# Recurrent image layer with residual, normalisation, convolution and four-direction selective scan

A Trainium2 kernel in raw Bass, and a series of changes to it. Each change is traced through the code, then its result is given.

Each engine runs its own instruction stream, and counted semaphores order the streams. A recurrent phase walks the 196 tokens two per loop trip, and a second phase takes the 32 images as 16 pairs through projection, normalisation and a nine-tap convolution, spilling `x1`, `z` and `xc` to DRAM. The last phase runs four directions of 12 groups per pair: ACT makes `decays`, the DVE runs `m1`, `scan` and `m3` on a ring of three buffers, and the PE runs `spread` into PSUM banks 0 to 3 and `reduce` into banks 4 and 5. Beside those groups the engines prepare the next direction through `bc_proj`, `read_bc`, `small_parts` and `softplus`, and finish the previous pair through `mean`, `var`, `out_proj` and `residual`. The sync engine reloads the spilled data for each pair and stores `o_sb`.

## The inputs

The reference program's inputs, by name, type and shape:

~~~text
x: float32 [32, 14, 14, 384]
L0_conv_Wx: float32 [1152, 384]
L0_conv_bx: float32 [1152]
L0_conv_Wh: float32 [1152, 384]
L0_conv_bh: float32 [1152]
L0_conv_Wp: float32 [384, 384]
L1_conv_in_proj_w: float32 [384, 384]
L1_conv_conv_w: float32 [192, 1, 3, 3]
L1_conv_conv_b: float32 [192]
L1_conv_x_proj_w: float32 [4, 56, 192]
L1_conv_dt_projs_w: float32 [4, 192, 24]
L1_conv_dt_projs_b: float32 [4, 192]
L1_conv_A_logs: float32 [768, 16]
L1_conv_Ds: float32 [768]
L1_conv_out_norm_g: float32 [192]
L1_conv_out_norm_b: float32 [192]
L1_conv_out_proj_w: float32 [384, 192]
~~~

## The kernel

This version passes the check below. Parts that the changes do not touch are left out, as marked.

~~~python
from contextlib import ExitStack
import concourse.bass as bass
from concourse import mybir
F32 = mybir.dt.float32
BF16 = mybir.dt.bfloat16
ALU = mybir.AluOpType
ACT = mybir.ActivationFunctionType
B, H, W, C = 32, 14, 14, 384
T = H * W
KC = C // 128
NJ = 4
CJ = C // NJ
SEQ = KC * B
G3 = 3 * CJ
GN = 12
PAIRS = B // 2
DI = C // 2
N = 16
R = 24
K4 = 4
T2 = 2 * T
TC = 3 * T
GRP = 12
GC = 4 * T
RING = 3
EPS = 1e-5
A_LOG_MAX = 88.72
SMALL = 0.022
P_CW, P_CB, P_DTB, P_AL, P_DS, P_G, P_B = 0, 9, 10, 14, 78, 82, 83
NP = 84
def build(nc, x_seq, x_pair, wx, wh, bx, bh, wp, win, par, xproj, dtproj, wout, out):
    x1_dram = nc.dram_tensor("x1_dram", [PAIRS, 128, KC * T2], F32)
    z_dram = nc.dram_tensor("z_dram", [PAIRS, 128, TC], F32)
    xc_dram = nc.dram_tensor("xc_dram", [PAIRS + 1, 128, TC], F32)
    with ExitStack() as ctx:
        def sb(name, shape, dt=F32):
            return ctx.enter_context(nc.sbuf_tensor(name, shape, dt))
        def sem(name):
            return ctx.enter_context(nc.semaphore(name))
# ... lines 40 to 45 left out
        par2 = sb("par2", [128, NP])
        gavg = sb("gavg", [128, KC, C])
        bias_parts = sb("bias_parts", [96, NJ, 4 * CJ], BF16)
        ones_bf = sb("ones_bf", [96, 32], BF16)
        ident = sb("ident", [128, 128])
        sel = sb("sel", [96, N, 3, 128], BF16)
        bc_w = sb("bc_w", [128, K4, 2, 3, 128])
        dt_w = sb("dt_w", [128, K4, 3, 128])
        wout01 = sb("wout01", [128, C])
        wout2 = sb("wout2", [128, 2, C])
        avg = sb("avg", [128, 6, 128])
        a01 = sb("a01", [128, K4 * N])
        a2 = sb("a2", [128, K4 * N])
        abias01 = sb("abias01", [128, K4 * N])
        abias2 = sb("abias2", [128, K4 * N])
        dsum01 = sb("dsum01", [128, 1])
        dsum2 = sb("dsum2", [128, 1])
        neg_half = sb("neg_half", [128, SEQ])
        stats = sb("stats", [128, SEQ, 4, 3])
# ... lines 65 to 88 left out
        ps = ctx.enter_context(nc.psum_tensor("ps", [128, 8, 512], F32))
# ... lines 90 to 92 left out
        def carve(cols, shape=None):
            a = arena[:, used[0]:used[0] + cols]
            used[0] += cols
            return a
# ... lines 97 to 133 left out
        convs = ((pad01, conv01_out, 2 * H + 1, par01, s["conv01_step"]), (pad2, conv2_out, H, par2, s["conv2_step"]))
        def conv_taps(eng, i, taps):
            for tap in taps:
                for pad, conv, rows, table, step in convs:
                    win_ = pad[:, tap // 3:tap // 3 + rows, tap % 3:tap % 3 + W]
                    dst = conv[:, 0:rows, :]
                    wv = table[:, P_CW + tap:P_CW + tap + 1]
                    if tap == 0:
                        ins = eng.tensor_scalar(dst, win_, wv, table[:, P_CB:P_CB + 1], ALU.mult, ALU.add)
                    else:
                        eng.wait_ge(step, i * 9 + tap)
                        ins = eng.scalar_tensor_tensor(dst, win_, wv, dst, ALU.mult, ALU.add)
                    ins.then_inc(step, 1)
        def two_images(rows):
            return rows.rearrange("p (b r) w -> p b r w", b=2)[:, :, 0:H, :]
        def group_aps(g):
# ... lines 150 to 153 left out
            return (lambda a: a[:, T2:TC].unsqueeze(1).unsqueeze(1).broadcast_to([128, 2, 2, T]),
                    lambda bank: ps[:, bank:bank + 2, 0:T2].rearrange("p m (q t) -> p m q t", q=2),
                    lambda a: a.rearrange("p (m q t) -> p m q t", m=2, q=2))
        def ring_of(k, g):
            return (k * GRP + g) % RING, da[k // 2][(k % 2 * GRP + g) % RING]
        block = ctx.enter_context(nc.Block())
        NWL = 22
        HALF = T // 2
        @block.sync
        def _(sp):
            loads = [
                (wx_sb[:, :, :, :], wx), (wh_sb[:, :, :, :], wh), (wp_sb[:, :, :], wp), (win_sb[:, :, :], win),
                (par01[:, :], par[0:128, :]), (par2[0:64, :], par[128:DI, :]), (par2[64:128, :], par[128:DI, :]),
                (wout01[:, :], wout[0:128, :]), (wout2[0:64, 0, :], wout[128:DI, :]), (wout2[64:128, 1, :], wout[128:DI, :]),
            ]
            stage = x1[:, :, :].rearrange("p a b -> p (a b)")
            n56 = K4 * (R + 2 * N)
            loads += [(stage[:, 0:n56], xproj[0:128, :]), (stage[0:64, n56:2 * n56], xproj[128:DI, :]),
                      (stage[64:128, n56:2 * n56], xproj[128:DI, :])]
            for dst, src in loads:
                sp.dma_start(dst, src).then_inc(s["wload"], 16)
            sp.wait_ge(s["staging_clear"], 3)
            sp.dma_start(dt_w[96:96 + R, :, 0, :], dtproj[:, :, 0:128]).then_inc(s["wload"], 16)
            sp.dma_start(dt_w[96:96 + R, :, 1, 0:64], dtproj[:, :, 128:DI]).then_inc(s["wload"], 16)
            sp.dma_start(dt_w[96:96 + R, :, 2, 64:128], dtproj[:, :, 128:DI]).then_inc(s["wload"], 16)
            for q in range(3):
                sp.dma_start(x_in[32 * q:32 * q + 1, :, :].rearrange("p a b -> p (a b)")[:, 0:NJ * G3],
# ... lines 181 to 189 left out
            def spill_b(i):
                sp.wait_ge(s["z_ready"], i * 2 + 2)
                sp.dma_start(dram(z_dram, i), z_out[:, :]).then_inc(s["z_spilled"], 16)
                sp.wait_ge(s["xc_ready"], i * 2 + 2)
                sp.dma_start(dram(xc_dram, i), xc_out[:, :]).then_inc(s["xc_spilled"], 16)
            def spill_a(i):
                sp.wait_ge(s["x1_ready"], i + 1)
                sp.wait_ge(s["x1_spilled"], i * 16)
                sp.dma_start(dram(x1_dram, i), flat(x1)).then_inc(s["x1_spilled"], 16)
# ... lines 199 to 213 left out
            def fin_loads(i):
                sp.dma_start(xc_fin, dram(xc_dram, i)).then_inc(s["fin_x"], 16)
                sp.dma_start(z_fin, dram(z_dram, i)).then_inc(s["fin_z"], 16)
                sp.dma_start(flat(x1), dram(x1_dram, i)).then_inc(s["fin_x1"], 16)
            def next_x(i):
                sp.wait_ge(s["du_ready"], i * 4 + 4)
                sp.dma_start(xc, dram(xc_dram, i + 1)).then_inc(s["xc_loaded"], 16)
            def store(i):
                sp.wait_ge(s["o_ready"], i * 3 + 3)
                sp.dma_start(dram(out, i), o_sb.rearrange("p a b -> p (a b)")).then_inc(s["out_stored"], 16)
            fin_loads(0)
            next_x(0)
            with sp.Fori(1, PAIRS) as i:
                store(i - 1)
                sp.wait_ge(s["fin_x"], i * 16)
                sp.wait_ge(s["fin_z"], i * 16)
                sp.wait_ge(s["fin_x1"], i * 16)
                fin_loads(i)
                next_x(i)
            store(PAIRS - 1)
            sp.wait_ge(s["out_stored"], 16 * PAIRS)
        @block.gpsimd
        def _(pool):
            pool.memset(dt_w[:, :, :, :], 0.0).then_inc(s["staging_clear"], 1)
# ... lines 238 to 278 left out
            def tok(t):
                return arena[:, bass.ds(t * SEQ, SEQ)] if not isinstance(t, int) else arena[:, t * SEQ:(t + 1) * SEQ]
            def keep(t, p):
                pool.wait_ge(s["h_ready"], t + 2)
                pool.tensor_copy(tok(t), h_t[:, p, :]).then_inc(s["hist_done"], 1)
# ... lines 284 to 292 left out
            def rstd_c(i):
                pool.wait_ge(s["gn_step"], i * 8 + 7)
                pool.tensor_tensor(grstd[:, 0:6], gsum[:, 0:6], neg_half[:, 0:6], ALU.pow).then_inc(s["rstd_ready"], 1)
# ... lines 296 to 299 left out
            def small_parts(st, b):
                pool.wait_ge(s["xdbl_ready"], 2 * st + 2)
                pool.tensor_tensor(resid[0:96, :], xdbl[0:96, :], bcs[b][0:96, :], ALU.subtract).then_inc(s["resid_ready"], 1)
                pool.wait_ge(s["mid_ready"], 2 * st + 2)
                pool.tensor_tensor(bcs[b][64:96, :], resid[64:96, :], midt[64:96, :], ALU.subtract).then_inc(s["parts_ready"], 1)
            def deltas(st, k, b, first=False):
                pool.wait_ge(s["parts_ready"], st + 1)
                pool.wait_ge(s["soft_step"], 3 * st + 3)
                pool.tensor_tensor(poly, poly, soft, ALU.mult).then_inc(s["series_step"], 1)
# ... lines 309 to 317 left out
                if not first:
                    pool.wait_ge(s["da_ready"], (st - 1) * GRP)
                pool.tensor_tensor(delta[b], lnp, relu, ALU.add).then_inc(s["delta_ready"], 1)
                pool.wait_ge(s["delta_ready"], st + 1)
                if not first:
                    pool.wait_ge(s["m1_done"], (st - 1) * GRP)
                pool.tensor_tensor(du[b], delta[b], xt if k % 2 else xc, ALU.mult).then_inc(s["du_ready"], 1)
            pool.wait_ge(s["xc_loaded"], 16)
            small_parts(0, 0)
            deltas(0, 0, 0, True)
            def pair(i):
                for k in range(K4):
                    st = i * K4 + (k + 1)
                    small_parts(st, (k + 1) % 2)
                    deltas(st, (k + 1) % K4, (k + 1) % 2)
# ... lines 333 to 336 left out
        def _(dve):
            dve.memset(ones_bf[:, :], 1.0).then_inc(s["const_ready"], 1)
            dve.memset(h_nat[:, :], 0.0).then_inc(s["const_ready"], 1)
            dve.memset(h_t[:, 1, :], 0.0).then_inc(s["h_ready"], 1)
            dve.memset(bc_w[:, :, :, :, :], 0.0).then_inc(s["bcw_step"], 1)
            dve.memset(avg[:, :, :], 0.0).then_inc(s["avg_ready"], 1)
            dve.wait_ge(s["avg_ready"], 1)
            dve.memset(avg[:, 0, :], 1.0 / DI).then_inc(s["avg_ready"], 1)
            dve.memset(avg[0:64, 1, :], 1.0 / DI).then_inc(s["avg_ready"], 1)
            dve.memset(avg[64:128, 2, :], 1.0 / DI).then_inc(s["avg_ready"], 1)
            dve.memset(avg[0:64, 3, 0:64], 1.0 / DI).then_inc(s["avg_ready"], 1)
            dve.memset(avg[64:128, 3, 64:128], 1.0 / DI).then_inc(s["avg_ready"], 1)
            dve.memset(wout2[64:128, 0, :], 0.0).then_inc(s["avg_ready"], 1)
            dve.memset(wout2[0:64, 1, :], 0.0).then_inc(s["avg_ready"], 1)
            dve.memset(avg[:, 4, 0:64], 1.0 / DI).then_inc(s["avg_ready"], 1)
            dve.memset(avg[:, 5, 64:128], 1.0 / DI).then_inc(s["avg_ready"], 1)
            dve.wait_ge(s["wload"], 16 * NWL)
            dve.wait_ge(s["bcw_step"], 1)
            stage = x1[:, :, :].rearrange("p a b -> p (a b)")
            n56 = K4 * (R + 2 * N)
            for rows, tile, img, col in ((slice(0, 128), 0, 0, 0), (slice(0, 128), 1, 1, 0),
                                         (slice(0, 64), 2, 0, n56), (slice(64, 128), 2, 1, n56)):
                src = stage[rows, col:col + n56].rearrange("p (k m) -> p k m", k=K4)
# ... lines 360 to 385 left out
            for src, dst, bias in ((par01, a01, abias01), (par2, a2, abias2)):
                src = src[:, P_AL:P_AL + K4 * N]
                dve.tensor_scalar(dst[:, :], src, A_LOG_MAX, None, ALU.min).then_inc(s["a_capped"], 1)
                dve.tensor_scalar(bias[:, :], src, A_LOG_MAX, -1e30, ALU.is_gt, ALU.mult).then_inc(s["a_capped"], 1)
            dve.tensor_reduce(dsum01[:, :], par01[:, P_DS:P_DS + K4], mybir.AxisListType.X, ALU.add).then_inc(s["avg_ready"], 1)
            dve.tensor_reduce(dsum2[:, :], par2[:, P_DS:P_DS + K4], mybir.AxisListType.X, ALU.add).then_inc(s["avg_ready"], 1)
            dve.wait_ge(s["a_exp"], 2)
            dve.tensor_scalar(a01[:, :], a01[:, :], -1.0, None, ALU.mult).then_inc(s["a_capped"], 1)
            dve.tensor_scalar(a2[:, :], a2[:, :], -1.0, None, ALU.mult).then_inc(s["a_capped"], 1)
            dve.wait_ge(s["a_capped"], 6)
            for dst, bias in ((a01, abias01), (a2, abias2)):
                dve.scalar_tensor_tensor(dst[:, :], bias[:, :], 0.0, dst[:, :], ALU.is_equal, ALU.mult).then_inc(s["avg_ready"], 1)
            for h in range(2):
                dve.wait_ge(s[f"xload{h}"], 16)
# ... lines 400 to 417 left out
            dve.wait_ge(s["a_g2"], 1)
            dve.tensor_scalar(gsum[:, :], ps[:, 3, 0:SEQ], 1.0 / T, EPS, ALU.mult, ALU.add).then_inc(s["a_gn"], 1)
            def step(t, p, first=False):
                dve.wait_ge(s["sig_ready"], t + 1)
                dve.tensor_tensor(rh[:, :], rz[:, 0:CJ], ps[:, p, G3:4 * CJ], ALU.mult).then_inc(s["rh_ready"], 1)
                dve.wait_ge(s["rh_ready"], t + 1)
                dve.tensor_tensor(cand_pre[:, :], rh[:, :], ps[:, p, 0:CJ], ALU.add).then_inc(s["pre_ready"], 1)
                dve.tensor_tensor(zh[:, :], rz[:, CJ:2 * CJ], h_nat[:, :], ALU.mult).then_inc(s["zh_ready"], 1)
                dve.tensor_scalar(omz[:, :], rz[:, CJ:2 * CJ], -1.0, 1.0, ALU.mult, ALU.add).then_inc(s["omz_ready"], 1)
                dve.wait_ge(s["omz_ready"], t + 1)
                dve.wait_ge(s["tanh_ready"], t + 1)
                dve.tensor_tensor(blend[:, :], omz[:, :], cand[:, :], ALU.mult).then_inc(s["blend_ready"], 1)
                dve.wait_ge(s["blend_ready"], t + 1)
                dve.wait_ge(s["zh_ready"], t + 1)
                dve.tensor_tensor(h_nat[:, :], blend[:, :], zh[:, :], ALU.add).then_inc(s["hnat_ready"], 1)
                dve.wait_ge(s["hnat_ready"], t + 1)
                if not first:
                    dve.wait_ge(s["hist_done"], t - 1)
                dve.transpose(h_t[:, p, :], h_nat[:, :]).then_inc(s["h_ready"], 1)
            dve.wait_ge(s["const_ready"], 2)
            step(0, 0, True)
            step(1, 1, True)
            with dve.Fori(1, T // 2) as i:
                for p in range(2):
                    step(i * 2 + p, p)
# ... lines 443 to 445 left out
            def add_and_stats(i, first=False):
                dve.wait_ge(s["yproj_ready"], i + 1)
                dve.wait_ge(s["xin_ready"], i * 16 + 16)
                if not first:
                    dve.wait_ge(s["x1_spilled"], i * 16)
                    dve.wait_ge(s["xhat_ready"], i * 6)
                dve.tensor_tensor(x1[:, :, :], x_in[:, :, :], ps[:, 0:3, 0:T2], ALU.add).then_inc(s["x1_ready"], 1)
                dve.wait_ge(s["x1_ready"], i + 1)
                for kc in range(KC):
                    for b in range(2):
                        dve.bn_stats(st6[:, 2 * kc + b, :, :].rearrange("p a b -> p (a b)"),
                                     x1[:, kc, b * T:(b + 1) * T]).then_inc(s["stats_ready"], 1)
                dve.wait_ge(s["stats_ready"], i * 6 + 6)
                dve.tensor_tensor(gsum[:, 0:6], mean2[:, :, 0], mean2[:, :, 1], ALU.add).then_inc(s["gn_step"], 1)
            def deviations(i):
                dve.wait_ge(s["g1_ready"], i + 1)
                dve.tensor_scalar(gmean[:, 0:6], ps[:, 6, 0:6], 0.5, None, ALU.mult).then_inc(s["gn_step"], 1)
                dve.wait_ge(s["gn_step"], i * 8 + 2)
                dve.tensor_tensor(dv, mean2, gmean[:, 0:6].unsqueeze(2).broadcast_to([128, 6, 2]), ALU.subtract
                                  ).then_inc(s["gn_step"], 1)
                dve.wait_ge(s["gn_step"], i * 8 + 3)
                dve.tensor_tensor(dv, dv, dv, ALU.mult).then_inc(s["gn_step"], 1)
                dve.wait_ge(s["gn_step"], i * 8 + 4)
                dve.scalar_tensor_tensor(dv, dv, float(T // 2), st6[:, :, :, 2], ALU.mult, ALU.add).then_inc(s["gn_step"], 1)
                dve.wait_ge(s["gn_step"], i * 8 + 5)
                dve.tensor_tensor(gsum[:, 0:6], dv[:, :, 0], dv[:, :, 1], ALU.add).then_inc(s["gn_step"], 1)
            def variance(i):
                dve.wait_ge(s["g2_ready"], i + 1)
                dve.tensor_scalar(gsum[:, 0:6], ps[:, 7, 0:6], 1.0 / T, EPS, ALU.mult, ALU.add).then_inc(s["gn_step"], 1)
            def normalise(i, first=False):
                dve.wait_ge(s["rstd_ready"], i + 1)
                dve.scalar_tensor_tensor(gmean[:, 0:6], gmean[:, 0:6], -1.0, grstd[:, 0:6], ALU.mult, ALU.mult
                                         ).then_inc(s["gn_step"], 1)
                dve.wait_ge(s["gn_step"], i * 8 + 8)
                if not first:
                    dve.wait_ge(s["inproj_ready"], i + 0)
                for c in range(6):
                    v = (slice(None), c // 2, slice(c % 2 * T, c % 2 * T + T))
                    dve.tensor_scalar(xhat[v], x1[v], grstd[:, c:c + 1], gmean[:, c:c + 1], ALU.mult, ALU.add
                                      ).then_inc(s["xhat_ready"], 1)
            def convolve(i, taps):
                if taps[0] == 0:
                    dve.wait_ge(s["pad_ready"], i * 2 + 2)
                    dve.wait_ge(s["xc_ready"], i * 2)
                conv_taps(dve, i, taps)
            add_and_stats(0, True)
            deviations(0)
            variance(0)
            normalise(0, True)
            with dve.Fori(1, PAIRS) as i:
                add_and_stats(i)
                convolve(i - 1, range(0, 4))
                deviations(i)
                convolve(i - 1, range(4, 7))
                variance(i)
                convolve(i - 1, range(7, 9))
                normalise(i)
            convolve(PAIRS - 1, range(9))
            dve.wait_ge(s["inproj_ready"], PAIRS)
            for q in range(RING):
                for d in range(2):
                    z0 = da[d][q].rearrange("p (r t) -> p r t", t=T)
                    dve.memset(z0[:, :, 0:1] if d == 0 else z0[:, :, T - 1:T], 0.0).then_inc(s["d_zero"], 1)
            dve.wait_ge(s["d_zero"], 2 * RING)
            def m1(i, k, g, G, b, first=False):
                dux, bank, view = group_aps(g)
                q, _ = ring_of(k, g)
                if g == 0:
                    dve.wait_ge(s["du_ready"], i * K4 + (k + 1))
                dve.wait_ge(s["bb_ready"], G + 1)
                if not first:
                    dve.wait_ge(s["red_done"], G - (RING - 1))
                dve.tensor_tensor(view(hb[q]), dux(du[b]), bank(0), ALU.mult).then_inc(s["m1_done"], 1)
            def scan(k, g, G):
                q, dec = ring_of(k, g)
                dve.wait_ge(s["m1_done"], G + 1)
                dve.wait_ge(s["da_ready"], G + 1)
                st = hb[q]
# ... lines 524 to 528 left out
            def m3(k, g, G):
                _, bank, view = group_aps(g)
                q, _ = ring_of(k, g)
                dve.wait_ge(s["scan_done"], G + 1)
                dve.wait_ge(s["cb_ready"], G + 1)
                dve.tensor_tensor(view(hb[q]), view(hb[q]), bank(2), ALU.mult).then_inc(s["m3_done"], 1)
            def drain(i):
                dve.wait_ge(s["red_done"], (i + 1) * (K4 * GRP))
                dve.wait_ge(s["fin_x"], i * 16 + 16)
                dve.scalar_tensor_tensor(ysb[:, 0:T2], xc_fin[:, 0:T2], dsum01[:, 0:1], ps[:, 4, 0:T2], ALU.mult, ALU.add
# ... lines 539 to 541 left out
            def centre(i):
                dve.wait_ge(s["mean_ready"], i + 1)
                dve.tensor_tensor(yc[:, 0:T2], ysb[:, 0:T2], ps[:, 6, 0:T2], ALU.subtract).then_inc(s["yc_ready"], 1)
                dve.tensor_tensor(yc[:, T2:TC], ysb[:, T2:TC], ps[:, 7, 0:T], ALU.subtract).then_inc(s["yc_ready"], 1)
            def gate(i):
                dve.wait_ge(s["rstd2_step"], i * 3 + 3)
                dve.wait_ge(s["fin_z"], i * 16 + 16)
                for lo, hi, table in ((0, T2, par01), (T2, TC, par2)):
                    dve.scalar_tensor_tensor(yc[:, lo:hi], yc[:, lo:hi], table[:, P_G:P_G + 1], ysq[:, lo:hi],
                                             ALU.mult, ALU.mult).then_inc(s["norm_step"], 1)
                dve.wait_ge(s["norm_step"], i * 2 + 2)
                for lo, hi, table in ((0, T2, par01), (T2, TC, par2)):
                    dve.scalar_tensor_tensor(yc[:, lo:hi], yc[:, lo:hi], table[:, P_B:P_B + 1], z_fin[:, lo:hi],
                                             ALU.add, ALU.mult).then_inc(s["gated"], 1)
            def residual(i, oc):
                dve.wait_ge(s["oproj_ready"], i * 3 + (oc + 1))
                dve.wait_ge(s["fin_x1"], i * 16 + 16)
                if oc == 0:
                    dve.wait_ge(s["out_stored"], i * 16)
                dve.tensor_tensor(o_sb[:, oc, :], x1[:, oc, :], ps[:, 6 + oc % 2, 0:T2], ALU.add).then_inc(s["o_ready"], 1)
            def choose(st):
                dve.wait_ge(s["series_step"], 4 * st + 4)
                dve.scalar_tensor_tensor(poly, soft, SMALL, poly, ALU.is_lt, ALU.mult).then_inc(s["choice_ready"], 1)
            def pair(i, head):
                for k in range(K4):
                    for g in range(GRP):
                        G = i * (K4 * GRP) + (k * GRP + g)
                        scan(k, g, G)
                        k2, g2 = (k, g + 1) if g + 1 < GRP else (k + 1, 0)
                        if k2 < K4:
                            m1(i, k2, g2, G + 1, k2 % 2, head and k2 * GRP + g2 < RING)
                        else:
                            m1_next(i, G + 1)
                        m3(k, g, G)
                        if g == (10 if k == 0 else 7):
                            choose(i * K4 + (k + 1))
                        if not head:
                            if (k, g) == (0, 0):
                                drain(i - 1)
                            if (k, g) == (0, 2):
                                centre(i - 1)
                            if (k, g) == (0, 5):
                                gate(i - 1)
                            if (k, g) == (0, 10):
                                residual(i - 1, 0)
                            if (k, g) == (0, 11):
                                residual(i - 1, 1)
                            if (k, g) == (1, 1):
                                residual(i - 1, 2)
            def m1_next(i, G):
                dux, bank, view = group_aps(0)
                dve.wait_ge(s["du_ready"], i * K4 + (K4 + 1))
                dve.wait_ge(s["bb_ready"], G + 1)
                dve.wait_ge(s["red_done"], G - (RING - 1))
                dve.tensor_tensor(view(hb[0]), dux(du[0]), bank(0), ALU.mult).then_inc(s["m1_done"], 1)
            choose(0)
            m1(0, 0, 0, 0, 0, True)
# ... lines 599 to 607 left out
        def _(act):
# ... lines 609 to 612 left out
            def step(t, p):
                act.wait_ge(s["gates_ready"], t + 1)
                act.activation(rz[:, :], ps[:, p, CJ:G3], ACT.Sigmoid).then_inc(s["sig_ready"], 1)
                act.wait_ge(s["pre_ready"], t + 1)
                act.activation(cand[:, :], cand_pre[:, :], ACT.Tanh).then_inc(s["tanh_ready"], 1)
            with act.Fori(0, T // 2) as i:
                for p in range(2):
# ... lines 620 to 634 left out
            def conv_silu(i, first=False):
                if not first:
                    act.wait_ge(s["xc_spilled"], i * 16)
                act.wait_ge(s["conv2_step"], i * 9 + 9)
                act.activation(xc_out[:, T2:TC], conv2_out[:, :, :].rearrange("p h w -> p (h w)"), ACT.Silu).then_inc(s["xc_ready"], 1)
                act.wait_ge(s["conv01_step"], i * 9 + 9)
                act.activation(xc_out[:, 0:T2].rearrange("p (b h w) -> p b h w", b=2, h=H), two_images(conv01_out[:, :, :]), ACT.Silu).then_inc(s["xc_ready"], 1)
            act.wait_ge(s["pad_zero"], 2)
            act.preload_act_table_set("silu_and_others")
# ... lines 644 to 650 left out
            def turn(i):
                act.wait_ge(s["xc_loaded"], i * 16 + 16)
                act.activation(xt.rearrange("p (r w h) -> p r h w", r=3, w=W),
                               xc.rearrange("p (r h w) -> p r h w", r=3, h=H), ACT.Copy).then_inc(s["xt_ready"], 1)
            def read_bc(st, b, first=False):
                act.wait_ge(s["bc_ready"], st + 1)
                if not first:
                    act.wait_ge(s["dt_ready"], st + 0)
                    act.wait_ge(s["parts_ready"], st + 0)
                    act.wait_ge(s["cb_ready"], (st - 1) * GRP)
                act.activation(xdbl[:, :], ps[:, 6, 0:T2], ACT.Copy).then_inc(s["xdbl_ready"], 1)
                act.activation(bcs[b][0:96, :], ps[0:96, 6, 0:T2], ACT.Copy).then_inc(s["xdbl_ready"], 1)
            def mid_parts(st, b):
                act.wait_ge(s["resid_ready"], st + 1)
                act.activation(bcs[b][32:64, :], resid[32:64, :], ACT.Copy).then_inc(s["mid_ready"], 1)
                act.activation(midt[64:96, :], resid[64:96, :], ACT.Copy).then_inc(s["mid_ready"], 1)
            def softplus(st, k, first=False):
                act.wait_ge(s["dt_ready"], st + 1)
                if not first:
                    act.wait_ge(s["delta_ready"], st + 0)
                for lo, hi, bank, table in ((0, T2, 7, par01), (T2, TC, 6, par2)):
                    bias = table[:, P_DTB + k:P_DTB + k + 1]
                    act.activation(soft[:, lo:hi], ps[:, bank, 0:hi - lo], ACT.Abs, bias=bias).then_inc(s["dt_read"], 1)
                    act.activation(relu[:, lo:hi], ps[:, bank, 0:hi - lo], ACT.Relu, bias=bias).then_inc(s["dt_read"], 1)
                act.wait_ge(s["dt_read"], 4 * st + 4)
                act.activation(soft, soft, ACT.Exp, scale=-1.0).then_inc(s["soft_step"], 1)
                act.wait_ge(s["soft_step"], 3 * st + 1)
                act.activation(lnp, soft, ACT.Ln, bias=1.0).then_inc(s["soft_step"], 1)
                act.activation(poly, soft, ACT.Copy, scale=1.0 / 3.0, bias=-0.5).then_inc(s["soft_step"], 1)
            def decays(i, k, g, G, b, first=False):
                _, dec = ring_of(k, g)
                r = dec.rearrange("p (r t) -> p r t", t=T)
                lo = 1 if k < 2 else 0
                if g == 0:
                    act.wait_ge(s["delta_ready"], i * K4 + (k + 1))
                if not first:
                    act.wait_ge(s["scan_done"], G - (RING - 1))
                if g < 8:
                    src = delta[b][:, 0:T2].rearrange("p (r t) -> p r t", r=2)[:, :, lo:lo + T - 1]
                    for m in range(2):
                        n = 2 * g + m
                        ins = act.activation(r[:, 2 * m:2 * m + 2, lo:lo + T - 1], src, ACT.Exp,
                                             scale=a01[:, k * N + n:k * N + n + 1], bias=abias01[:, k * N + n:k * N + n + 1])
                else:
                    for m in range(4):
                        n = 4 * (g - 8) + m
                        ins = act.activation(r[:, m, lo:lo + T - 1], delta[b][:, T2 + lo:T2 + lo + T - 1], ACT.Exp,
                                             scale=a2[:, k * N + n:k * N + n + 1], bias=abias2[:, k * N + n:k * N + n + 1])
                ins.then_inc(s["da_ready"], 1)
            def square(i):
                act.wait_ge(s["yc_ready"], i * 2 + 2)
                act.activation(ysq, yc, ACT.Square).then_inc(s["ysq_ready"], 1)
            def rstd(i):
                act.wait_ge(s["var_ready"], i + 1)
                act.activation(ysq[:, 0:T2], ps[:, 6, 0:T2], ACT.Ln, bias=EPS
                               ).then_inc(s["rstd2_step"], 1)
                act.activation(ysq[:, T2:TC], ps[:, 7, 0:T], ACT.Ln, bias=EPS).then_inc(s["rstd2_step"], 1)
                act.wait_ge(s["rstd2_step"], i * 3 + 2)
                act.activation(ysq, ysq, ACT.Exp, scale=-0.5).then_inc(s["rstd2_step"], 1)
            def pair(i, head):
                for k in range(K4):
                    st = i * K4 + (k + 1)
                    kn, b = (k + 1) % K4, (k + 1) % 2
                    slots = (5, 6, 8) if k == 0 else (3, 4, 5)
                    for g in range(GRP):
                        decays(i, k, g, i * (K4 * GRP) + (k * GRP + g), k % 2, head and k * GRP + g < RING)
                        if k == 0 and not head:
                            if g == 4:
                                square(i - 1)
                            if g == 5:
                                rstd(i - 1)
                        if g == slots[0]:
                            read_bc(st, b)
                        if g == slots[1]:
                            mid_parts(st, b)
                        if g == slots[2]:
                            softplus(st, kn)
                        if k == 3 and g == 9:
                            turn(i + 1)
            turn(0)
            read_bc(0, 0, True)
            mid_parts(0, 0)
            softplus(0, 0, True)
            act.wait_ge(s["avg_ready"], 14)
            act.wait_ge(s["d_zero"], 2 * RING)
            pair(0, True)
            with act.Fori(1, PAIRS) as i:
                pair(i, False)
            square(PAIRS - 1)
            rstd(PAIRS - 1)
        @block.tensor
        def _(pe):
            def group_average(src, bank, cols, done):
                for oc in range(KC):
                    ks = [k for k in range(KC) if abs(k - oc) < 2]
                    for k in ks:
                        mm = pe.matmul(ps[:, bank, oc * cols:(oc + 1) * cols], gavg[:, k, oc * 128:(oc + 1) * 128],
                                       src[:, k * cols:(k + 1) * cols], start=(k == ks[0]), stop=(k == ks[-1]))
                mm.then_inc(done, 1)
            pe.wait_ge(s["gavg_step"], 3)
            pe.wait_ge(s["a_gn"], 1)
# ... lines 752 to 754 left out
            def x_part(p):
# ... lines 756 to 758 left out
                for k in range(KC):
                    for j in range(NJ):
                        mm = pe.matmul(ps[32 * j:32 * j + 32, p, 0:G3], x_cur[:, p, 32 * k:32 * k + 32],
                                       wx_sb[:, k, j, :], start=False, stop=False)
                mm.then_inc(s["xpart_done"], 1)
            def h_part(p):
                for k in range(KC):
                    for j in range(NJ):
                        mm = pe.matmul(ps[32 * j:32 * j + 32, p, CJ:4 * CJ], h_t[:, 1 - p, 32 * k:32 * k + 32],
                                       wh_sb[:, k, j, :], start=False, stop=(k == KC - 1))
                mm.then_inc(s["gates_ready"], 1)
            pe.wait_ge(s["wload"], 16 * NWL)
            pe.wait_ge(s["bias_step"], 5)
# ... lines 772 to 785 left out
            def y_proj(i, first=False):
                if not first:
                    pe.wait_ge(s["x1_ready"], i + 0)
                for oc in range(KC):
                    for k in range(KC):
                        col = i * 2 + k * 32
                        rhs = seq[:, :, col:col + 2] if isinstance(i, int) else seq[:, :, bass.ds(col, 2)]
                        mm = pe.matmul(ps[:, oc, 0:T2].rearrange("p (b t) -> p b t", b=2), wp_sb[:, k, oc * 128:(oc + 1) * 128],
                                       rhs.rearrange("p t b -> p b t"), start=(k == 0), stop=(k == KC - 1))
                mm.then_inc(s["yproj_ready"], 1)
            def in_proj(i, first=False):
                pe.wait_ge(s["xhat_ready"], i * 6 + 6)
# ... lines 798 to 803 left out
                for col, lo in ((0, 128), (T, DI + 128)):
                    for k in range(KC):
                        for b in range(2):
                            mm = pe.matmul(ps[64 * b:64 * b + 64, 4, col:col + T], win_sb[:, k, lo:lo + 64],
                                           xhat[:, k, b * T:(b + 1) * T], start=(k == 0), stop=(k == KC - 1))
                mm.then_inc(s["inproj_ready"], 1)
            def norm_sums(i):
                pe.wait_ge(s["gn_step"], i * 8 + 1)
# ... lines 812 to 825 left out
            def bc_proj(i, k, st, first=False):
                x = xt if k % 2 else xc
                pe.wait_ge(s["xc_loaded"], i * 16 + 16)
                if k % 2:
                    pe.wait_ge(s["xt_ready"], i + 1)
                if not first:
                    pe.wait_ge(s["dt_read"], 4 * st)
                for bc in range(2):
                    for tile in range(3):
                        mm = pe.matmul(ps[:, 6, bc * T:(bc + 1) * T], bc_w[:, k, bc, tile, :], x[:, tile * T:(tile + 1) * T],
                                       start=(tile == 0), stop=(tile == 2))
                mm.then_inc(s["bc_ready"], 1)
            def dt_proj(k, st):
                pe.wait_ge(s["xdbl_ready"], 2 * st + 2)
                pe.matmul(ps[:, 7, 0:T2], dt_w[:, k, 0, :], xdbl[:, :], start=True, stop=True)
                pe.matmul(ps[:, 6, 0:T], dt_w[:, k, 1, :], xdbl[:, 0:T], start=True, stop=False)
                pe.matmul(ps[:, 6, 0:T], dt_w[:, k, 2, :], xdbl[:, T:T2], start=False, stop=True).then_inc(s["dt_ready"], 1)
            def spread(g, part, bank, b, done):
                rhs = bcs[b][0:96, part * T:(part + 1) * T]
                for m in range(4):
                    n, kind = (2 * g + m // 2, m % 2) if g < 8 else (4 * (g - 8) + m, 2)
                    mm = pe.matmul(ps[:, bank + m // 2, m % 2 * T:m % 2 * T + T], sel[:, n, kind, :], rhs, start=True, stop=True)
                mm.then_inc(done, 1)
            def reduce(k, g, G, start, stop):
                q, _ = ring_of(k, g)
                runs = 2 if g < 8 else 4
                pe.wait_ge(s["m3_done"], G + 1)
                for m in range(runs):
                    cols = GC // runs
                    bank = 4 if g < 8 else 5
                    src = hb[q][:, m * cols:(m + 1) * cols]
                    dst = ps[:, bank, 0:cols]
                    if k % 2:
                        src = src.rearrange("p (r w h) -> p r h w", w=W, h=H)
                        dst = dst.rearrange("p (r h w) -> p r h w", h=H, w=W)
                    mm = pe.matmul(dst, ident[:, :], src, start=(start and m == 0), stop=(stop and m == runs - 1))
                mm.then_inc(s["red_done"], 1)
            def first_of_pair(k, g):
                return k == 0 and g in (0, 8)
            def last_of_pair(k, g):
                return k == K4 - 1 and g in (7, GRP - 1)
# ... lines 867 to 873 left out
            def mean(i):
                pe.wait_ge(s["y_drained"], i * 2 + 2)
                pe.wait_ge(s["dt_read"], (i + 1) * 16 + 4)
                averages(i, ysb, s["mean_ready"])
            def var(i):
                pe.wait_ge(s["ysq_ready"], i + 1)
                averages(i, ysq, s["var_ready"])
            def out_proj(i, oc):
                bank = 6 + oc % 2
                pe.wait_ge(s["gated"], i * 2 + 2)
                if oc == 2:
                    pe.wait_ge(s["o_ready"], i * 3 + 1)
                c = slice(oc * 128, (oc + 1) * 128)
                pe.matmul(ps[:, bank, 0:T2], wout01[:, c], yc[:, 0:T2], start=True, stop=False)
                for b in range(2):
                    mm = pe.matmul(ps[:, bank, b * T:(b + 1) * T], wout2[:, b, c],
                                   yc[:, T2:TC], start=False, stop=(b == 1))
                mm.then_inc(s["oproj_ready"], 1)
            def pair(i, head):
                for k in range(K4):
                    st = i * K4 + (k + 1)
                    inext, kn = (i, k + 1) if k + 1 < K4 else (i + 1, 0)
                    s1, s2 = (4, 6) if k == 0 else (2, 3)
                    for g in range(GRP):
                        G = i * (K4 * GRP) + (k * GRP + g)
                        if g == 0:
                            pe.wait_ge(s["parts_ready"], st)
                        if not (head and k == 0 and g == 0):
                            pe.wait_ge(s["m1_done"], G + 0)
                        spread(g, 0, 0, k % 2, s["bb_ready"])
                        if not (head and k == 0 and g == 0):
                            pe.wait_ge(s["m3_done"], G + 0)
                        spread(g, 1, 2, k % 2, s["cb_ready"])
                        if (k, g) != (0, 0):
                            kp, gp = (k, g - 1) if g else (k - 1, GRP - 1)
                            if (kp, gp) == (0, 0) and not head:
                                pe.wait_ge(s["y_drained"], i * 2)
                            reduce(kp, gp, G - 1, first_of_pair(kp, gp), last_of_pair(kp, gp))
                        elif not head:
                            reduce(K4 - 1, GRP - 1, G - 1, False, True)
                        if k == 0 and not head:
                            if g == 1:
                                mean(i - 1)
                            if g == 3:
                                var(i - 1)
                            if g >= 9:
                                if g == 9:
                                    pe.wait_ge(s["dt_read"], 4 * st + 4)
                                out_proj(i - 1, g - 9)
                        if g == s1:
                            if k == 0 and not head:
                                pe.wait_ge(s["rstd2_step"], i * 3)
                            if k == 1 and not head:
                                pe.wait_ge(s["o_ready"], i * 3)
                            bc_proj(inext, kn, st)
                        if g == s2:
                            dt_proj(kn, st)
            pe.wait_ge(s["bcw_step"], 13)
            pe.wait_ge(s["sel_step"], 13)
            pe.wait_ge(s["ident_ready"], 1)
            pe.wait_ge(s["z_ready"], 2 * PAIRS)
            pe.wait_ge(s["pad_ready"], 2 * PAIRS)
            pe.wait_ge(s["gn_step"], 8 * PAIRS)
            pe.wait_ge(s["avg_ready"], 14)
            bc_proj(0, 0, 0, True)
            dt_proj(0, 0)
            pair(0, True)
            with pe.Fori(1, PAIRS) as i:
                pair(i, False)
            pe.wait_ge(s["parts_ready"], PAIRS * K4 + 1)
            pe.wait_ge(s["m1_done"], PAIRS * K4 * GRP)
            spread(0, 0, 0, 0, s["bb_ready"])
            reduce(K4 - 1, GRP - 1, PAIRS * K4 * GRP - 1, False, True)
            mean(PAIRS - 1)
            var(PAIRS - 1)
            for oc in range(KC):
                if oc == 0:
                    pe.wait_ge(s["rstd2_step"], 3 * PAIRS)
                out_proj(PAIRS - 1, oc)
def dram(t, i):
    return t[i] if isinstance(i, int) else t[bass.ds(i, 1), :, :].rearrange("o p c -> (o p) c")
def flat(t):
    return t[:, :, :].rearrange("p a b -> p (a b)")
def kernel(**inputs):
    import numpy as np
    import concourse.bacc as bacc
    from concourse.bass_utils import run_bass_kernel_spmd as run
# ... lines 961 to 982 left out
    for name, v in lay.items():
        v = np.ascontiguousarray(v)
        arrays[name] = v
        args.append(nc.dram_tensor(name, v.shape, mybir.dt.from_np(v.dtype), kind="ExternalInput").ap())
    args.append(nc.dram_tensor("out_0", (PAIRS, 128, KC * T2), F32, kind="ExternalOutput").ap())
# ... lines 988 to 992 left out
~~~

## The check

Each version is built for the chip and then run in the instruction-level simulator with its race detector on. The run must end, and the outputs must be finite and agree with the reference within bounds. A version can fail by a data race (a PSUM bank conflict among them), a semaphore race, a deadlock, NaN or inf, wrong values, a read of memory that it has not written, or a refusal by the build. The simulator fills memory that was never written with NaN and refuses most reads of bytes that still belong to an earlier tile.

## Change 1, to the kernel above

~~~diff
--- before.py
+++ after.py
@@ -52,7 +52,7 @@
         bc_w = sb("bc_w", [128, K4, 2, 3, 128])
         dt_w = sb("dt_w", [128, K4, 3, 128])
         wout01 = sb("wout01", [128, C])
-        wout2 = sb("wout2", [128, 2, C])
+        wout2 = sb("wout2", [128, C])
         avg = sb("avg", [128, 6, 128])
         a01 = sb("a01", [128, K4 * N])
         a2 = sb("a2", [128, K4 * N])
@@ -164,7 +164,7 @@
             loads = [
                 (wx_sb[:, :, :, :], wx), (wh_sb[:, :, :, :], wh), (wp_sb[:, :, :], wp), (win_sb[:, :, :], win),
                 (par01[:, :], par[0:128, :]), (par2[0:64, :], par[128:DI, :]), (par2[64:128, :], par[128:DI, :]),
-                (wout01[:, :], wout[0:128, :]), (wout2[0:64, 0, :], wout[128:DI, :]), (wout2[64:128, 1, :], wout[128:DI, :]),
+                (wout01[:, :], wout[0:128, :]), (wout2[0:64, :], wout[128:DI, :]), (wout2[64:128, :], wout[128:DI, :]),
             ]
             stage = x1[:, :, :].rearrange("p a b -> p (a b)")
             n56 = K4 * (R + 2 * N)
@@ -346,8 +346,6 @@
             dve.memset(avg[64:128, 2, :], 1.0 / DI).then_inc(s["avg_ready"], 1)
             dve.memset(avg[0:64, 3, 0:64], 1.0 / DI).then_inc(s["avg_ready"], 1)
             dve.memset(avg[64:128, 3, 64:128], 1.0 / DI).then_inc(s["avg_ready"], 1)
-            dve.memset(wout2[64:128, 0, :], 0.0).then_inc(s["avg_ready"], 1)
-            dve.memset(wout2[0:64, 1, :], 0.0).then_inc(s["avg_ready"], 1)
             dve.memset(avg[:, 4, 0:64], 1.0 / DI).then_inc(s["avg_ready"], 1)
             dve.memset(avg[:, 5, 64:128], 1.0 / DI).then_inc(s["avg_ready"], 1)
             dve.wait_ge(s["wload"], 16 * NWL)
@@ -731,7 +729,7 @@
             read_bc(0, 0, True)
             mid_parts(0, 0)
             softplus(0, 0, True)
-            act.wait_ge(s["avg_ready"], 14)
+            act.wait_ge(s["avg_ready"], 12)
             act.wait_ge(s["d_zero"], 2 * RING)
             pair(0, True)
             with act.Fori(1, PAIRS) as i:
@@ -886,8 +884,8 @@
                 c = slice(oc * 128, (oc + 1) * 128)
                 pe.matmul(ps[:, bank, 0:T2], wout01[:, c], yc[:, 0:T2], start=True, stop=False)
                 for b in range(2):
-                    mm = pe.matmul(ps[:, bank, b * T:(b + 1) * T], wout2[:, b, c],
-                                   yc[:, T2:TC], start=False, stop=(b == 1))
+                    mm = pe.matmul(ps[:, bank, b * T:(b + 1) * T], wout2[64 * b:64 * b + 64, c],
+                                   yc[64 * b:64 * b + 64, T2:TC], start=False, stop=(b == 1))
                 mm.then_inc(s["oproj_ready"], 1)
             def pair(i, head):
                 for k in range(K4):
@@ -934,7 +932,7 @@
             pe.wait_ge(s["z_ready"], 2 * PAIRS)
             pe.wait_ge(s["pad_ready"], 2 * PAIRS)
             pe.wait_ge(s["gn_step"], 8 * PAIRS)
-            pe.wait_ge(s["avg_ready"], 14)
+            pe.wait_ge(s["avg_ready"], 12)
             bc_proj(0, 0, 0, True)
             dt_proj(0, 0)
             pair(0, True)
~~~

`wout2` becomes one `[128, C]` buffer without zero halves, `out_proj` contracts 64 partitions per image, and the two `avg_ready` thresholds become 12. Two things are to be checked: whether the two 64-row matmuls of `out_proj` add each image's product to its own columns of a bank they share, and whether 12 is the count `avg_ready` reaches only after the last write to `a01` and `a2`.

`out_proj` first runs a 128-row matmul with `start=True` over columns `0:T2`. Then `b = 0` takes rows 0 to 63 into columns 0 to 195, and `b = 1` takes rows 64 to 127 into columns 196 to 391, both with `start=False`. Executed one after the other, each would add its image's product to its own columns.

The two stationary operands start at SBUF partitions 0 and 64, so they sit in different row tiles of the PE array. Each has 128 weight columns, so both write partitions 0 to 127 of bank `6 + oc % 2`, and no wait stands between them. The Trainium skill's page "PSUM — Partial Sum Buffer" says that different row tiles may not access one bank at the same time, that software must order them, and that four or more fp32 columns per matmul raise the collision error. Here there are 196. Disjoint columns do not separate them.

For `avg_ready`, eight `avg` memsets, two `dsum` reductions and the writes of `a01` and `a2` make 12, so that threshold holds. The first `out_proj(i - 1, 0)` already puts two unordered writes into bank 6.

Verdict: it fails with a data race.

Result: the version failed with a data race.

~~~text
PsumBankConflict: PSUM bank conflict (core 0): PE WRITE(ps) and the earlier PE WRITE(ps) both use PSUM bank 6, partitions 0-31, and nothing orders them: the earlier instruction is PE instruction #6838 and engine PE is only synchronized with PE instructions through #6828. PSUM collision: two Tensor Engine matmuls from different row tiles (stationary operands at SBUF partitions 0 and 64, tiling mode 64x128) write the same PSUM bank quadrant (partitions 0-127 and 0-127) without ordering. The PE array runs different row tiles of one tiling mode concurrently; on trn2 this is NRT error 1004 (PSUM_COLLISION) at 4 or more fp32 columns per matmul and silently wrong sums at 1-2 columns. Order the two with a semaphore wait, or put them on different banks. (neuron-cc's scheduler fences such pairs, in a pass concourse does not run; Tile serializes the accesses to each PSUM bank.)
[cut]
~~~

## Change 2, to the kernel above

~~~diff
--- before.py
+++ after.py
@@ -556,8 +556,6 @@
             def residual(i, oc):
                 dve.wait_ge(s["oproj_ready"], i * 3 + (oc + 1))
                 dve.wait_ge(s["fin_x1"], i * 16 + 16)
-                if oc == 0:
-                    dve.wait_ge(s["out_stored"], i * 16)
                 dve.tensor_tensor(o_sb[:, oc, :], x1[:, oc, :], ps[:, 6 + oc % 2, 0:T2], ALU.add).then_inc(s["o_ready"], 1)
             def choose(st):
                 dve.wait_ge(s["series_step"], 4 * st + 4)
~~~

`residual` no longer waits on `out_stored` before its first write of a pair into `o_sb`. Two things are to be checked: whether the DMA of `store(i - 1)` has finished reading `o_sb` before `residual(i, 0)` writes it, by an order that the remaining wait on `fin_x1` supplies, and whether `out_stored` still counts correctly with only the final wait on `16 * PAIRS`.

On the sync engine, `store(i - 1)` issues its DMA out of `o_sb`, and `fin_loads(i)` follows on the same queue. Both the store and the load of `flat(x1)` have 128 partitions on each side, so each is split over all 16 DMA engines and uses the same 16 rings. The Trainium skill's page "DMA: Bandwidth & Descriptors" states that, within one queue of one engine, when a later descriptor completes an earlier one has finished reading, though not writing.

`residual(i, 0)` waits for `fin_x1` at `i * 16 + 16`. Load `i + 1` cannot be issued before `store(i)`, which needs `o_ready` at `i * 3 + 3`, so only loads 0 to `i` can have posted and every engine's share of load `i` must have completed. Each engine has then finished reading `o_sb` for `store(i - 1)`. The DVE's overwrite needs only that read to be over.

The store's write to `out` may still be in flight, but each pair has its own rows. Sixteen stores post 16 each, so the final wait on `16 * PAIRS`, 256, is met only when all have landed.

Verdict: it passes the check.

Result: the version passed the check.

## Change 3, to the kernel above

This one passes the check and is taken as given; a later change starts from it.

~~~diff
--- before.py
+++ after.py
@@ -483,10 +483,11 @@
                     v = (slice(None), c // 2, slice(c % 2 * T, c % 2 * T + T))
                     dve.tensor_scalar(xhat[v], x1[v], grstd[:, c:c + 1], gmean[:, c:c + 1], ALU.mult, ALU.add
                                       ).then_inc(s["xhat_ready"], 1)
-            def convolve(i, taps):
+            def convolve(i, taps, first=False):
                 if taps[0] == 0:
                     dve.wait_ge(s["pad_ready"], i * 2 + 2)
-                    dve.wait_ge(s["xc_ready"], i * 2)
+                    if not first:
+                        dve.wait_ge(s["xc_ready"], i * 2)
                 conv_taps(dve, i, taps)
             add_and_stats(0, True)
             deviations(0)
~~~

## Change 4, on top of change 3

~~~diff
--- before.py
+++ after.py
@@ -424,8 +424,8 @@
                 dve.tensor_tensor(cand_pre[:, :], rh[:, :], ps[:, p, 0:CJ], ALU.add).then_inc(s["pre_ready"], 1)
                 dve.tensor_tensor(zh[:, :], rz[:, CJ:2 * CJ], h_nat[:, :], ALU.mult).then_inc(s["zh_ready"], 1)
                 dve.tensor_scalar(omz[:, :], rz[:, CJ:2 * CJ], -1.0, 1.0, ALU.mult, ALU.add).then_inc(s["omz_ready"], 1)
+                dve.wait_ge(s["tanh_ready"], t + 1)
                 dve.wait_ge(s["omz_ready"], t + 1)
-                dve.wait_ge(s["tanh_ready"], t + 1)
                 dve.tensor_tensor(blend[:, :], omz[:, :], cand[:, :], ALU.mult).then_inc(s["blend_ready"], 1)
                 dve.wait_ge(s["blend_ready"], t + 1)
                 dve.wait_ge(s["zh_ready"], t + 1)
@@ -493,14 +493,17 @@
             deviations(0)
             variance(0)
             normalise(0, True)
-            with dve.Fori(1, PAIRS) as i:
+            def norm_and_convolve(i, first=False):
                 add_and_stats(i)
-                convolve(i - 1, range(0, 4))
+                convolve(i - 1, range(0, 4), first)
                 deviations(i)
                 convolve(i - 1, range(4, 7))
                 variance(i)
                 convolve(i - 1, range(7, 9))
                 normalise(i)
+            norm_and_convolve(1, True)
+            with dve.Fori(2, PAIRS) as i:
+                norm_and_convolve(i)
             convolve(PAIRS - 1, range(9))
             dve.wait_ge(s["inproj_ready"], PAIRS)
             for q in range(RING):
@@ -557,8 +560,6 @@
             def residual(i, oc):
                 dve.wait_ge(s["oproj_ready"], i * 3 + (oc + 1))
                 dve.wait_ge(s["fin_x1"], i * 16 + 16)
-                if oc == 0:
-                    dve.wait_ge(s["out_stored"], i * 16)
                 dve.tensor_tensor(o_sb[:, oc, :], x1[:, oc, :], ps[:, 6 + oc % 2, 0:T2], ALU.add).then_inc(s["o_ready"], 1)
             def choose(st):
                 dve.wait_ge(s["series_step"], 4 * st + 4)
@@ -897,11 +898,10 @@
                     s1, s2 = (4, 6) if k == 0 else (2, 3)
                     for g in range(GRP):
                         G = i * (K4 * GRP) + (k * GRP + g)
-                        if g == 0:
-                            pe.wait_ge(s["parts_ready"], st)
-                        if not (head and k == 0 and g == 0):
-                            pe.wait_ge(s["m1_done"], G + 0)
-                        spread(g, 0, 0, k % 2, s["bb_ready"])
+                        if g == GRP - 1:
+                            pe.wait_ge(s["parts_ready"], st + 1)
+                        pe.wait_ge(s["m1_done"], G + 1)
+                        spread((g + 1) % GRP, 0, 0, (k if g < GRP - 1 else k + 1) % 2, s["bb_ready"])
                         if not (head and k == 0 and g == 0):
                             pe.wait_ge(s["m3_done"], G + 0)
                         spread(g, 1, 2, k % 2, s["cb_ready"])
@@ -938,12 +938,11 @@
             pe.wait_ge(s["avg_ready"], 14)
             bc_proj(0, 0, 0, True)
             dt_proj(0, 0)
+            pe.wait_ge(s["parts_ready"], 1)
+            spread(0, 0, 0, 0, s["bb_ready"])
             pair(0, True)
             with pe.Fori(1, PAIRS) as i:
                 pair(i, False)
-            pe.wait_ge(s["parts_ready"], PAIRS * K4 + 1)
-            pe.wait_ge(s["m1_done"], PAIRS * K4 * GRP)
-            spread(0, 0, 0, 0, s["bb_ready"])
             reduce(K4 - 1, GRP - 1, PAIRS * K4 * GRP - 1, False, True)
             mean(PAIRS - 1)
             var(PAIRS - 1)
~~~

The PE issues each bank-0 `spread` one group ahead, `residual` drops its `out_stored` wait, the first `norm_and_convolve` is peeled, and two waits in `step` swap. Two things are to be checked: whether each early `spread` finds its `bcs` half complete and banks 0 and 1 free without a cycle of waits, and whether `store(i - 1)` has read `o_sb` before `residual(i, 0)` writes it.

The PE posts `bb_ready` once before `pair`, then iteration `G` spreads group `G + 1` and raises it to `G + 2`, which the next `m1` asks for. After 768 groups it is 769, the count the last `m1_next` needs. `pe.wait_ge(s["m1_done"], G + 1)` means group `G` has been read out of banks 0 and 1. The `bcs` half changes at `g == GRP - 1`, where `parts_ready` at `st + 1` follows `small_parts(st, (k + 1) % 2)`, itself behind `xdbl_ready` and `mid_ready`. Its `bc_proj` came at group 4 or 2. On the DVE, `m1` of `G` precedes `m3` of `G - 1` and needs PE iterations only through `G - 1`, so no circle closes.

`store(i - 1)` precedes `fin_loads(i)` on one queue, both over 128 partitions and hence 16 engines. By the Trainium skill's page "DMA: Bandwidth & Descriptors", a later descriptor's completion means the earlier one on that engine's queue has finished reading. `fin_x1` at `i * 16 + 16` needs all 16 engines, so `o_sb` has been read.

The peeled call omits a wait for `xc_ready` at 0, and both swapped waits still precede `blend`.

Verdict: it passes the check.

Result: the version passed the check.

## Change 5, to the kernel above

~~~diff
--- before.py
+++ after.py
@@ -711,7 +711,7 @@
                 for k in range(K4):
                     st = i * K4 + (k + 1)
                     kn, b = (k + 1) % K4, (k + 1) % 2
-                    slots = (5, 6, 8) if k == 0 else (3, 4, 5)
+                    slots = (6, 7, 9) if k == 0 else (4, 5, 7)
                     for g in range(GRP):
                         decays(i, k, g, i * (K4 * GRP) + (k * GRP + g), k % 2, head and k * GRP + g < RING)
                         if k == 0 and not head:
@@ -731,7 +731,7 @@
             read_bc(0, 0, True)
             mid_parts(0, 0)
             softplus(0, 0, True)
-            act.wait_ge(s["avg_ready"], 14)
+            act.wait_ge(s["avg_ready"], 12)
             act.wait_ge(s["d_zero"], 2 * RING)
             pair(0, True)
             with act.Fori(1, PAIRS) as i:
~~~

The ACT engine issues `read_bc`, `mid_parts` and `softplus` one or two groups later, and its `avg_ready` threshold before `pair(0, True)` becomes 12. Two things are to be checked: whether the final writes to `a01` and `a2` are ordered before `decays` reads them, and whether the waits in `dt_proj`, `choose` and `out_proj` can all be met with the later `slots`.

`avg_ready` has ten posts from memsets and two from the `dsum` reductions; the writes of `a01` and `a2` are posts 13 and 14. ACT's threshold of 12 does not cover them. The PE, however, keeps `pe.wait_ge(s["avg_ready"], 14)` before `bc_proj(0, 0, 0, True)`, whose last matmul posts `bc_ready`. ACT's `read_bc(0, 0, True)` waits for `bc_ready` at 1 and stands before `pair(0, True)`, so every `decays` follows both writes.

`dt_proj` sits at group 6 for `k == 0` and group 3 otherwise, and now needs a `read_bc` behind `decays` of group 6 or 4. Those wait for the scans of groups 3 and 1, whose spreads the PE has already issued; `bc_proj` came at group 4 or 2. `softplus` now follows `decays` of group 9 or 7. `choose` stands at group 10 or 7, after a scan that needed those same decays. `out_proj` at group 9 waits for `dt_read` at `4 * st + 4`, four posts per `softplus`; `decays` of group 9 needs the scan of group 6, while PE iteration 9 already required `m3` of group 8. Every wait has its producer ahead of it.

Verdict: it passes the check.

Result: the version passed the check.

## Change 6, on top of change 4

~~~diff
--- before.py
+++ after.py
@@ -225,6 +225,7 @@
             next_x(0)
             with sp.Fori(1, PAIRS) as i:
                 store(i - 1)
+                sp.wait_ge(s["out_stored"], i * 16)
                 sp.wait_ge(s["fin_x"], i * 16)
                 sp.wait_ge(s["fin_z"], i * 16)
                 sp.wait_ge(s["fin_x1"], i * 16)
@@ -560,6 +561,8 @@
             def residual(i, oc):
                 dve.wait_ge(s["oproj_ready"], i * 3 + (oc + 1))
                 dve.wait_ge(s["fin_x1"], i * 16 + 16)
+                if oc == 0:
+                    dve.wait_ge(s["out_stored"], i * 16)
                 dve.tensor_tensor(o_sb[:, oc, :], x1[:, oc, :], ps[:, 6 + oc % 2, 0:T2], ALU.add).then_inc(s["o_ready"], 1)
             def choose(st):
                 dve.wait_ge(s["series_step"], 4 * st + 4)
~~~

The sync engine now waits for `out_stored` to reach `i * 16` after `store(i - 1)`, and `residual` waits for the same count before its first write to `o_sb`. Two things are to be checked: whether the sync engine's new wait can be met in every iteration without holding up a load that `store(i - 1)` depends on, and whether `i * 16` in `residual` counts every store that reads the old `o_sb`.

In trip `i` the sync engine has issued `store(0)` to `store(i - 1)`, each adding 16 to `out_stored`, so `i * 16` is reached once the store just issued lands. That DMA needs nothing further from any engine. Before it, `store(i - 1)` waits for `o_ready` at `3 * i`, which comes from `residual(i - 1, 0)` to `residual(i - 1, 2)`. These need `fin_x1` at `i * 16`, that is, load `i - 1`, issued one trip earlier or before the loop. The loads behind the new wait are `fin_loads(i)` and `next_x(i)`, which `store(i - 1)` does not use, so the wait holds up nothing it depends on.

`residual(i, 0)` waits for `out_stored` at `i * 16` before writing `o_sb`. `store(i)` needs `o_ready` at `i * 3 + 3`, which `residual(i, 2)` supplies, so only stores 0 to `i - 1` can have posted. Their full total is exactly `i * 16`, so no early post from a later store can fill the count, and all 16 engines of each have finished. For `i = 0` the threshold is 0, and no store has yet read the buffer. Every read of the old `o_sb` precedes the overwrite.

Verdict: it passes the check.

Result: the version passed the check.
